# A change to a kernel

A Trainium2 kernel in raw Bass. Each change is traced through the code before it is run; then its result is given, and at the end why.

## The inputs

From the reference program:

~~~python
kernel_name = 'mk_adj_resnorm_d2_adj_512_10e2f9'
_drawn_inputs = setup_inputs
def setup_inputs(seed: int = 0):
    np.random.seed(seed)
    _w = jnp.asarray
    def _rec_inputs():
        import jax
        import jax.numpy as jnp
        _gk = jax.random.key(seed)
        x = -0.0005207 + 1.001 * jax.random.normal(jax.random.fold_in(_gk, 1), (16, 1024, 512), jnp.float32)
        _w = (1.0 + jnp.arange(1024, dtype=jnp.float32)) ** -0.5
        _w = _w / _w.mean()
        _pij = jnp.clip(0.015625 * _w[:, None] * _w[None, :], 0.0, 1.0)
        _a = jax.random.uniform(jax.random.fold_in(_gk, 2), (16, 1024, 1024)) < _pij
        _a = jnp.logical_or(_a, jnp.eye(1024, dtype=bool))
        _af = _a.astype(jnp.float32)
        adj = _af
        return x, adj
    x, adj = _rec_inputs()
    def _L0_gnn_setup():
        import jax, jax.numpy as jnp
        import numpy as np
        N = 4096
        F_IN = 512
        UNITS = 64
        HEADS = 8
        NEG_BIG = -10000000000.0
        key = jax.random.key(seed)
        ks = jax.random.split(key, 7)
        X = jax.random.normal(ks[0], (1, N, F_IN), dtype=jnp.float32)
        A = (jax.random.uniform(ks[1], (1, N, N)) < 0.008).astype(jnp.float32)
        A = jnp.maximum(A, jnp.eye(N, dtype=jnp.float32)[None])
        glorot = lambda k, shp: jax.random.uniform(k, shp, jnp.float32, -1.0, 1.0) * jnp.sqrt(6.0 / (shp[-2] + shp[-1]))
        W = glorot(ks[2], (HEADS, F_IN, UNITS))
        b = jnp.zeros((HEADS, UNITS), dtype=jnp.float32)
        a_self = glorot(ks[3], (HEADS, UNITS, 1))[..., 0]
        a_neigh = glorot(ks[4], (HEADS, UNITS, 1))[..., 0]
        return {'X': X, 'A': A, 'W': W, 'b': b, 'a_self': a_self, 'a_neigh': a_neigh}
    _L0_gnn_all = _L0_gnn_setup()
    _L0_gnn_in = {k: v for k, v in _L0_gnn_all.items() if k in ('W', 'b', 'a_self', 'a_neigh', )}
    del _L0_gnn_all
    def _L1_gnn_setup():
        import jax, jax.numpy as jnp
        import numpy as np
        EPS = 1e-06
        key = jax.random.key(seed)
        k1, k2, k3 = jax.random.split(key, 3)
        B, N, F, O = (8, 4096, 512, 512)
        x = jax.random.normal(k1, (B, N, F), dtype=jnp.float32)
        adj = jax.random.uniform(k2, (B, N, N), dtype=jnp.float32)
        W = jax.random.normal(k3, (O, 2 * F), dtype=jnp.float32) * (1.0 / np.sqrt(2 * F))
        return {'x': x, 'adj': adj, 'W': W}
    _L1_gnn_all = _L1_gnn_setup()
    _L1_gnn_in = {k: v for k, v in _L1_gnn_all.items() if k in ('W', )}
    del _L1_gnn_all
    return {
        "x": x,
        "adj": adj,
        "L0_gnn_W": _L0_gnn_in["W"],
        "L0_gnn_b": _L0_gnn_in["b"],
        "L0_gnn_a_self": _L0_gnn_in["a_self"],
        "L0_gnn_a_neigh": _L0_gnn_in["a_neigh"],
        "L1_gnn_W": _L1_gnn_in["W"],
    }
def setup_inputs(seed=0):
    import zlib
    import numpy as np
    out = dict(_drawn_inputs(seed))
    spreads = {'L0_gnn_b': (0.0, 0.1)}
    factors = {}
    for name, (base, spread) in spreads.items():
        noise = np.random.default_rng([zlib.crc32(name.encode()), seed]).standard_normal(out[name].shape)
        drawn = base * np.exp(spread * noise) if base else spread * noise
        out[name] = jnp.asarray(drawn.astype(out[name].dtype))
    for name, factor in factors.items():
        out[name] = (out[name] * factor).astype(out[name].dtype)
    return out
~~~

## The kernel

This version passes the check below. Parts that the changes do not touch are left out, as marked.

~~~python
from contextlib import ExitStack
import concourse.bass as bass
from concourse import mybir
F32 = mybir.dt.float32
F32R = mybir.dt.float32r
BF16 = mybir.dt.bfloat16
F16 = mybir.dt.float16
ALU = mybir.AluOpType
ACT = mybir.ActivationFunctionType
AX = mybir.AxisListType
P = 128
LN_EPS = 1e-5
DEG_EPS = 1e-6
SLOPE = 0.2
STEP = 2.0 ** 100
X1_SCALE = 2.0 ** 11
MASK_SLOTS = 6
STEP_SLOTS = 3
PARTS = 3
class Signal:
    def __init__(self, sem, per_batch):
        self.sem, self.per_batch = sem, per_batch
    def wait(self, engine, batch, count):
        assert 0 < count <= self.per_batch
        engine.wait_ge(self.sem, batch * self.per_batch + count)
def gat_sage_kernel(nc, x, adj, gat_w, gat_b, gat_self, gat_neigh, sage_w, out):
    B, N, D = x.shape
    H, _, U = gat_w.shape
    T = N // P
    KC = D // P
    HALF = T // 2
    U1 = U + 1
    HU = H * U
    SC = 2 * H
    BANK = 512
# ... lines 36 to 47 stand in the diff
        def sem(name):
            return ctx.enter_context(nc.semaphore(name))
        ident = sb("ident", [P, P], F32)
# ... lines 51 to 54 left out
        bias_bc = sb("bias_bc", [P, HU], F32)
# ... lines 56 to 62 left out
        xs = sb("xs", [P, T, D], F32)
# ... lines 64 to 66 left out
        def head_buffer(k):
            return pool32[:, k * 2 * T * U1:(k + 1) * 2 * T * U1].rearrange("p (k t u) -> p k t u", k=2, t=T)
        val32 = head_buffer(0)
        weighted = head_buffer(1).rearrange("p k t u -> p (k t u)").rearrange("p (t k u) -> p t k u", k=2, u=U1)
        feat = sb("feat", [P, T, H, U1], F32)
        trh = sb("trh", [P, KC, HALF * P], F32R)
        trl = sb("trl", [P, KC, HALF * P], F32R)
# ... lines 74 to 83 left out
        val = sb("val", [P, 2, PARTS, 2, T, U1], BF16)
# ... lines 85 to 89 left out
        dn = sb("dn", [P, T, H], F32)
        ts = sb("ts", [P, T, H], F32)
        ts_lo = sb("ts_lo", [P, T, H], F32)
        ts_hi = sb("ts_hi", [P, T, H], F32)
        key_w = sb("key_w", [P, 2, T, H], F32)
        qry_w = sb("qry_w", [P, 2, T, H], F32)
        rden = sb("rden", [P, T, H], F32)
# ... lines 97 to 110 stand in the diff
        y_out = mask32[:, 2 * D:4 * D].rearrange("p (s d) -> p s d", s=2)
        w_raw = feat[:, 0:4, :, :].rearrange("p a b c -> p (a b c)")[:, 0:KC * HU].rearrange(
            "p (c n) -> p c n", c=KC)
# ... lines 114 to 116 left out
        sage_raw = xs[:, :, :].rearrange("p t d -> p (t d)").rearrange("p (c f) -> p c f", c=KC)
        pick32 = o2s[0:48, 0, 0:H]
        bank = [ctx.enter_context(nc.psum_tensor(f"bank{k}", [P, BANK], F32)) for k in range(6)]
        pair = ctx.enter_context(nc.psum_tensor("pair", [P, 2 * BANK], F32))
        bank += [pair[:, 0:BANK], pair[:, BANK:2 * BANK]]
        w_in = [sem(f"w_in{k}") for k in range(4)]
        pool_const, consts = sem("pool_const"), sem("consts")
# ... lines 124 to 128 left out
        def signal(name, per_batch):
            return Signal(sem(name), per_batch)
# ... lines 131 to 136 left out
        ft_ps = signal("ft_ps", T)
        ft_sb = signal("ft_sb", T)
# ... lines 139 to 147 left out
        weights = signal("weights", 4)
        chain = signal("chain", CHAIN)
        sb_ps = signal("sb_ps", H)
# ... lines 151 to 165 stand in the diff
        last_head_ok = signal("last_head_ok", 1)
# ... lines 167 to 178 stand in the diff
        agg_ps = signal("agg_ps", 2 * KC)
        aggt_hi = signal("aggt_hi", 2 * KC)
        aggt_lo = signal("aggt_lo", 2 * KC)
        x1t_ps = signal("x1t_ps", T)
        x1t_hi = signal("x1t_hi", T)
        x1t_lo = signal("x1t_lo", T)
        o1_ps = signal("o1_ps", T)
        o2_ps = signal("o2_ps", T)
# ... lines 187 to 200 stand in the diff
        block = ctx.enter_context(nc.Block())
        @block.sync
        def _(sp):
            for c in range(KC):
                sp.dma_start(w_raw[:, c, :].rearrange("p (h u) -> p h u", h=H),
                             gat_w[:, col(c), :].rearrange("h p u -> p h u")).then_inc(w_in[0], 16)
            sp.dma_start(a_bc[:, 0, :], rows(gat_self)).then_inc(w_in[1], 16)
            sp.dma_start(a_bc[:, 1, :], rows(gat_neigh)).then_inc(w_in[1], 16)
            sp.dma_start(bias_bc[:, :], rows(gat_b)).then_inc(w_in[2], 16)
            sp.dma_start(sage_raw, sage_w.rearrange("(c p) f -> p c f", p=P)).then_inc(w_in[3], 16)
            sp.sem_inc(y_stored[0], 16)
            sp.sem_inc(y_stored[1], 16)
            def load_x(b, t):
                sp.dma_start(xs[:, t, :], x[b, t * P:(t + 1) * P, :]).then_inc(x_in[t].sem, 16)
# ... lines 215 to 243 left out
        def _(pool):
# ... lines 245 to 247 left out
            pool.affine_select(out=ident[:], in_=ident[:], compare_op=ALU.not_equal, fill=1.0, base=0,
                               pattern=[[-1, P]], channel_multiplier=1).then_inc(consts, 1)
# ... lines 250 to 253 left out
                pool.wait_ge(pool_const, 3 if base == 0 else 4)
            pool.tensor_copy(pick[:], pick32).then_inc(consts, 1)
            pool.wait_ge(consts, 1)
# ... lines 257 to 269 stand in the diff
                pool.tensor_tensor(feat[:, :, h, :], weighted[:, :, 0, :], weighted[:, :, 1, :],
# ... lines 271 to 296 stand in the diff
                act.activation(o, i, ACT.Copy, scale=scale).then_inc(s, 1)
# ... lines 298 to 314 stand in the diff
                    if t == HALF:
                        sc_ps.wait(act, b, 1)
                    if t >= HALF:
                        ft_ps.wait(act, b, t - HALF + 1)
                    copy(trh[:, :, col(t % HALF)], bank[t % 2][:].rearrange("p (k n) -> p k n", k=KC), xt_hi.sem)
                def cast_adj(t):
                    act.wait_ge(a_in[t % 2], b * (16 * T // 2) + 16 * (t // 2) + 16)
# ... lines 322 to 330 stand in the diff
                    copy(sc_row[:, half], bank[6][0:SC, :], sc_f32.sem)
                    copy(sc_hl[0:SC, half], bank[6][0:SC, :], sc_hi.sem)
                def self_scores(h):
# ... lines 334 to 336 left out
                    copy(s_bc[:], pair[:], sb_sb.sem)
                    sb_sb.wait(act, b, h + 1)
                def make_step(g):
                    h, jt = divmod(g, T)
                    if g >= STEP_SLOTS:
# ... lines 342 to 372 stand in the diff
                    for jt in range(T):
                        g = h * T + jt
                        if g >= 3:
                            make_step(g)
                        if jt == 3 and h + 1 < H:
                            value_p0(b, h + 1)
# ... lines 379 to 384 stand in the diff
                    x1t_ps.wait(act, b, t + 1)
                    if t >= 1:
# ... lines 387 to 400 stand in the diff
                        copy(trh[:, f, :], bank[AGG_BANKS[half][f]][:], aggt_hi.sem)
                def by_degree(t):
                    if t == 0:
                        rdeg_ok.wait(act, b, 1)
                    o2_ps.wait(act, b, t + 1)
                    if t >= 2:
# ... lines 407 to 415 stand in the diff
                    by_degree(t)
                    if t == HALF - 1:
                        agg_high(1)
# ... lines 419 to 424 left out
        def _(dve):
            dve.wait_ge(w_in[0], 16 * KC)
            dve.tensor_copy(w0h[:], w_raw).then_inc(w_ready, 1)
            dve.wait_ge(w_ready, 1)
            dve.tensor_tensor(w0l[:], w_raw, w0h[:].bitcast(F32), ALU.subtract).then_inc(w_ready, 1)
            dve.wait_ge(w_in[1], 32)
            dve.wait_ge(consts, N_CONST)
            n = 0
            for c in range(KC):
                for k in range(2):
                    dve.tensor_tensor(prod[:, 0], w_raw[:, c, :], a_bc[:, k, :], ALU.mult).then_inc(wa_step, 1)
                    dve.wait_ge(wa_step, n + 1)
                    dve.tensor_reduce(wa32[:, c, k * H:(k + 1) * H], prod[:, 0].rearrange("p (h u) -> p h u", h=H),
                                      AX.X, ALU.add).then_inc(wa_step, 1)
# ... lines 439 to 442 left out
            dve.tensor_tensor(wal, wa32[:], wah.bitcast(F32),
                              ALU.subtract).then_inc(w_ready, 1)
            for c in range(2 * KC):
# ... lines 446 to 461 stand in the diff
                for k in range(GROUPS):
                    q0, q1 = k * QPB, min(T, (k + 1) * QPB)
                    sums_ps.wait(dve, b, h * GROUPS + k + 1)
                    dve.tensor_tensor(
                        weighted[:, q0:q1], bank[3 * (h % 2) + k][:, 0:(q1 - q0) * 2 * U1].rearrange(
# ... lines 467 to 472 stand in the diff
                    ins.then_inc(chain.sem, 1)
                    steps[0] += 1
                def linked():
                    chain.wait(dve, b, steps[0])
                link(dve.memset(feat[:, :, :, U:U1], 1.0))
                def x_low(t):
                    xt_hi.wait(dve, b, t + 1)
                    c = t % HALF
                    dve.tensor_tensor(trl[:, :, col(c)], bank[t % 2][:].rearrange("p (k n) -> p k n", k=KC),
                                      trh[:, :, col(c)].bitcast(F32), ALU.subtract).then_inc(xt_lo.sem, 1)
                def adj_rows(t):
                    at_ps.wait(dve, b, t + 1)
                    dve.tensor_copy(adj_t[:, :, col(t)],
                                    bank[2 + t % 2][:].bitcast(BF16).rearrange("p (k n) -> p k n", k=T)).then_inc(
                        at_sb.sem, 1)
                def score_low(i):
                    half = slice(i * HALF * P, (i + 1) * HALF * P)
# ... lines 490 to 513 stand in the diff
                n_of = nmax[:, H:SC].unsqueeze(1).broadcast_to([P, T, H])
                dve.tensor_tensor(dn[:], sc_nat[:, :, H:SC], n_of, ALU.subtract).then_inc(weights_in.sem, 1)
                link(dve.tensor_tensor(ts[:], sc_nat[:, :, 0:H], n_of, ALU.add))
                dve.tensor_scalar(n_step[:], sc_nat[:, :, H:SC], STEP, None, ALU.mult).then_inc(weights_in.sem, 1)
# ... lines 518 to 527 stand in the diff
                    if g >= MASK_SLOTS:
                        h0, j0 = divmod(g - MASK_SLOTS, T)
# ... lines 530 to 532 left out
                            mask_used.wait(dve, b, h0 * (T - 1) + j0 + 1)
                    dve.tensor_tensor(mask[:, 0, g % MASK_SLOTS], step[:, g % STEP_SLOTS], adj_t[:, jt, :],
# ... lines 535 to 588 stand in the diff
                    link(dve.bn_stats(stats[:, t % 2], xs[:, t, :]))
# ... lines 590 to 614 stand in the diff
                    s = t % 2
                    if t >= 2:
                        y_ok.wait(dve, b, t - 1)
                    o2_sb.wait(dve, b, t + 1)
                    dve.tensor_tensor(z[:, s], bank[O1_BANKS[s]][:], o2s[:, s], ALU.add).then_inc(o_sum.sem, 1)
                    o_sum.wait(dve, b, t + 1)
                    dve.scalar_tensor_tensor(out=z[:, s], in0=z[:, s], scalar=0.0, in1=xs[:, t, :],
                                             op0=ALU.max, op1=ALU.add).then_inc(res_ok.sem, 1)
                    res_ok.wait(dve, b, t + 1)
# ... lines 624 to 632 stand in the diff
                    link(dve.reciprocal(rs1[:, s:s + 1], sd1[:, s:s + 1]))
                    linked()
                    dve.wait_ge(y_stored[s], b * (16 * T // 2) + 16 * (t // 2) + 16)
                    dve.tensor_scalar(y_out[:, s], z[:, s], mv1[:, s, 0:1], rs1[:, s:s + 1],
                                      ALU.subtract, ALU.mult).then_inc(y_ok.sem, 1)
                def agg_low(half):
                    for f in range(KC):
                        aggt_hi.wait(dve, b, half * KC + f + 1)
                        dve.tensor_tensor(trl[:, f, :], bank[AGG_BANKS[half][f]][:], trh[:, f, :].bitcast(F32),
                                          ALU.subtract).then_inc(aggt_lo.sem, 1)
                agg_low(0)
                x1t_low(1)
                for t in range(T):
                    if t == HALF - 1:
# ... lines 647 to 655 left out
        def _(pe):
            def mm(o, l, r, start, stop):
                return pe.matmul(o, l, r, start=start, stop=stop, skip_group_check=True)
            pe.wait_ge(consts, 1)
            pe.wait_ge(w_in[3], 16)
            for f in range(2 * KC):
                if f >= 2:
                    pe.wait_ge(w1_lo, f - 1)
                for c in range(KC):
                    ins = pe.transpose(bank[f % 2][:, col(c)], sage_raw[:, c, f * P:(f + 1) * P], ident[:])
# ... lines 666 to 668 left out
            pe.wait_ge(consts, N_CONST)
            def split_product(o, lh, ll, rh, rl, first=True, last=True):
                n = len(lh)
                for k in range(n):
                    for i, (a, c) in enumerate(((lh[k], rh[k]), (lh[k], rl[k]), (ll[k], rh[k]))):
                        ins = mm(o, a, c, first and k == 0 and i == 0, last and k == n - 1 and i == 2)
                return ins
            with pe.Fori(0, B) as b:
                def features(t):
                    xt_lo.wait(pe, b, t + 1)
                    if t >= 2:
                        ft_sb.wait(pe, b, t - 1)
                    c = t % HALF
                    split_product(bank[4 + t % 2][:], [trh[:, k, col(c)] for k in range(KC)],
                                  [trl[:, k, col(c)] for k in range(KC)], [w0h[:, k, :] for k in range(KC)],
                                  [w0l[:, k, :] for k in range(KC)]).then_inc(ft_ps.sem, 1)
                def scores(i):
                    xt_lo.wait(pe, b, (i + 1) * HALF)
                    if i == 1:
                        sc_f32.wait(pe, b, 1)
                        sc_lo.wait(pe, b, 1)
                    split_product(bank[6][:], [wah_wide[:, k * SC:k * SC + P] for k in range(KC)],
                                  [wal_wide[:, k * SC:k * SC + P] for k in range(KC)],
                                  [trh[:, k, :] for k in range(KC)],
                                  [trl[:, k, :] for k in range(KC)]).then_inc(sc_ps.sem, 1)
                def turn_x(t):
                    x_in[t].wait(pe, b, 16)
                    if t >= 2:
                        xt_lo.wait(pe, b, t - 1)
                    for k in range(KC):
                        ins = pe.transpose(bank[t % 2][:, col(k)], xs[:, t, col(k)], ident[:])
                    ins.then_inc(xt_ps.sem, 1)
                def turn_adj(t):
                    adj_cast.wait(pe, b, t + 1)
                    if t >= 2:
                        at_sb.wait(pe, b, t - 1)
                    for jt in range(T):
# ... lines 706 to 735 stand in the diff
                        weights_in.wait(pe, b, 4)
                    else:
                        sb_sb.wait(pe, b, h)
                    for i in range(2):
# ... lines 740 to 758 stand in the diff
                            for kind in range(2):
                                at = (2 * i + kind) * U1
                                for part in range(PARTS):
                                    ins = mm(bank[3 * (h % 2) + k][:, at:at + U1],
                                             mask[:, kind, g % MASK_SLOTS, col(q)],
                                             val[:, h % 2, part, kind, jt, :],
# ... lines 765 to 772 left out
                    if h == H - 1:
                        sb_sb.wait(pe, b, H)
                        for q in range(T):
                            for jt in range(T):
                                ins = mm(bank[7][:, q:q + 1], adj_t[:, jt, col(q)], ones_bf[:], jt == 0, jt == T - 1)
                        ins.then_inc(deg_ps.sem, 1)
                def aggregate(half, f, jt):
                    for i, r in enumerate((x1h, x1l)):
                        ins = mm(bank[AGG_BANKS[half][f]][:], r[:, jt, col(f)],
                                 adj_t[:, jt, half * HALF * P:(half + 1) * HALF * P],
# ... lines 783 to 785 left out
                def turn_x1(t):
                    if t >= 1:
                        x1t_lo.wait(pe, b, t)
                    for k in range(KC):
                        ins = pe.transpose(bank[5][:, col(k)], xs[:, t, col(k)], ident[:])
                    ins.then_inc(x1t_ps.sem, 1)
                def own(t):
# ... lines 793 to 795 left out
                    split_product(bank[O1_BANKS[t % 2]][:], [x1t_h[:, k, :] for k in range(KC)],
                                  [x1t_l[:, k, :] for k in range(KC)], [w1h[:, k, :] for k in range(KC)],
                                  [w1l[:, k, :] for k in range(KC)]).then_inc(o1_ps.sem, 1)
                def neighbours(t):
                    aggt_lo.wait(pe, b, (t // HALF + 1) * KC)
                    if t >= 1:
                        o2_sb.wait(pe, b, t)
                    c = t % HALF
                    split_product(bank[2][:], [trh[:, k, col(c)] for k in range(KC)],
                                  [trl[:, k, col(c)] for k in range(KC)], [w1h[:, KC + k, :] for k in range(KC)],
                                  [w1l[:, KC + k, :] for k in range(KC)]).then_inc(o2_ps.sem, 1)
                for jt in range(T):
# ... lines 808 to 813 stand in the diff
                        turn_x1(0)
                    if jt == 4:
# ... lines 816 to 844 left out
~~~

## The check

Each version is built for the chip and then run in the instruction-level simulator with its race detector on. The run must end, and the outputs must be finite and agree with the reference within bounds. A version can fail by a data race, a semaphore race, a deadlock, NaN or inf, wrong values, a read of memory that it has not written, or a refusal by the build. The simulator fills memory that was never written with NaN and refuses most reads of bytes that still belong to an earlier tile. The race detector takes semaphore waits and drains, with what follows from them, as order. Queue order serves between TensorE's matmuls and transposes, except in the row-tile case below; on another engine it does not order a compute instruction's write after an earlier compute instruction's read, whatever the distance. It also counts as data races, when nothing orders them, two engines on one PSUM bank and 32-partition quadrant, reads included; two matmuls from different row tiles of one tiling mode into one bank and quadrant; and two Pool instructions in which different Q7 cores both read or both write the same 16 partitions, the cores being counted from each operand's start partition. A wait on an engine's compute instruction covers its earlier compute instructions. Most reads of SBUF or PSUM bytes last written under another tensor's name are refused, padding included.

## Change 1, to the kernel above

~~~diff
--- before.py
+++ after.py
@@ -36,12 +36,17 @@
     TPB = BANK // P
     QPB = 3
     GROUPS = (T + QPB - 1) // QPB
-    POOL_KEYS = (1, 4, 6)
-    NPOOL = len(POOL_KEYS)
-    NDVE = T - NPOOL
+    lower_by, made = {}, [0, 0]
+    for h in range(H):
+        for jt in range(T):
+            by_pool = jt in (1, 4) or (jt == 6 and h < H - 1)
+            made[by_pool] += 1
+            lower_by[h, jt] = by_pool, made[by_pool]
+    NDVE, NPOOL = made
     AGG_BANKS = ((0, 1, 2, 6), (7, 3, 0, 1))
     O1_BANKS = (4, 6)
-    CHAIN = 5 + 5 * T
+    FIRST, SECOND = slice(0, HALF), slice(HALF, T)
+    CHAIN = 5 + 4 * T
     with ExitStack() as ctx:
         def sb(name, shape, dt):
             return ctx.enter_context(nc.sbuf_tensor(name, shape, dt))
@@ -97,14 +102,14 @@
         z = s_bc[:, :].rearrange("p (s d) -> p s d", s=2)
         stats = sb("stats", [P, 2, 6], F32)
         mv = sb("mv", [P, T, 2], F32)
-        ve = sb("ve", [P, T], F32)
         sd = sb("sd", [P, T], F32)
         rs = sb("rs", [P, T], F32)
         mv1 = sb("mv1", [P, 2, 2], F32)
-        ve1 = sb("ve1", [P, 2], F32)
         sd1 = sb("sd1", [P, 2], F32)
         rs1 = sb("rs1", [P, 2], F32)
         degc = sb("degc", [P, T], F32)
+        eps = sb("eps", [P, 2], F32)
+        nb = sb("nb", [P, T], F32)
         rdeg = sb("rdeg", [P, T], F32)
         mask32 = mask[:, :, :, :].rearrange("p k s n -> p (k s n)").bitcast(F32)
         o2s = mask32[:, 0:2 * D].rearrange("p (s d) -> p s d", s=2)
@@ -151,15 +156,15 @@
         sb_sb = signal("sb_sb", H)
         stepped = signal("stepped", H * T)
         mask1 = signal("mask1", H * T)
-        mask2_dve = signal("mask2_dve", H * NDVE)
-        mask2_pool = signal("mask2_pool", H * NPOOL)
+        mask2_dve = signal("mask2_dve", NDVE)
+        mask2_pool = signal("mask2_pool", NPOOL)
         mask_used = signal("mask_used", H * (T - 1))
         val_f32 = signal("val_f32", 2 * H)
-        val_p0 = signal("val_p0", H)
-        val_rest0 = signal("val_rest0", 1)
+        val_p0 = signal("val_p0", H + 1)
+        val_rest0 = signal("val_rest0", 2)
         val_rest = signal("val_rest", H - 1)
-        val_p1 = signal("val_p1", H)
-        val_p2 = signal("val_p2", H)
+        val_p1 = signal("val_p1", H + 1)
+        val_p2 = signal("val_p2", H + 1)
         sums_ps = signal("sums_ps", H * GROUPS)
         weighted_ok = signal("weighted_ok", H * GROUPS)
         head_ok = signal("head_ok", H - 1)
@@ -167,12 +172,12 @@
         deg_ps = signal("deg_ps", 1)
         deg_max = signal("deg_max", 1)
         rdeg_ok = signal("rdeg_ok", 1)
-        ln0_att = signal("ln0_att", T)
-        ln0_bias = signal("ln0_bias", T)
+        rden_ok = signal("rden_ok", 1)
+        ln0_norm = signal("ln0_norm", T)
         ln0_sum = signal("ln0_sum", T)
         ln0_mv = signal("ln0_mv", T)
-        ln0_ve = signal("ln0_ve", T)
         ln0_sd = signal("ln0_sd", T)
+        ln0_nb = signal("ln0_nb", T)
         x1_ok = signal("x1_ok", T)
         x1_hi = signal("x1_hi", T)
         x1_lo = signal("x1_lo", T)
@@ -187,14 +192,14 @@
         o2_sb = signal("o2_sb", T)
         o_sum = signal("o_sum", T)
         res_ok = signal("res_ok", T)
-        ln1_ve = signal("ln1_ve", T)
+        ln1_mv = signal("ln1_mv", T)
         ln1_sd = signal("ln1_sd", T)
         y_ok = signal("y_ok", T)
         def rows(v):
             return v.rearrange("h u -> (h u)").partition_broadcast(P)
         def col(c):
             return slice(c * P, (c + 1) * P)
-        N_CONST = 8
+        N_CONST = 10
         turnstile = sem("turnstile")
         def stand(engine):
             engine.sem_inc(turnstile, 1)
@@ -257,13 +262,14 @@
             pool.tensor_copy(ident_bf[:], ident[:]).then_inc(consts, 1)
             pool.memset(ones16[:], 1.0).then_inc(consts, 1)
             pool.memset(ones_bf[:], 1.0).then_inc(consts, 1)
+            pool.memset(eps[:, 0:1], LN_EPS / X1_SCALE ** 2).then_inc(consts, 1)
+            pool.memset(eps[:, 1:2], LN_EPS * X1_SCALE ** 2).then_inc(consts, 1)
             pool.memset(sc_hl[:].bitcast(F32), 0.0).then_inc(consts, 1)
             pool.memset(wah_wide[:].bitcast(F32), 0.0).then_inc(consts, 1)
             pool.memset(wal_wide[:].bitcast(F32), 0.0).then_inc(consts, 1)
-            pool.wait_ge(w_in[2], 16)
             def value_rest(b, h):
                 val_f32.wait(pool, b, 2 * h + 2)
-                val_p0.wait(pool, b, h + 1)
+                val_p0.wait(pool, b, h + 2)
                 pool.tensor_tensor(val32, val32, val[:, h % 2, 0], ALU.subtract).then_inc(val_rest.sem, 1)
             def add_branches(b, h):
                 weighted_ok.wait(pool, b, (h + 1) * GROUPS)
@@ -271,26 +277,37 @@
                                    ALU.add).then_inc(head_ok.sem, 1)
             with pool.Fori(0, B) as b:
                 for h in range(H):
-                    for i, jt in enumerate(POOL_KEYS):
+                    for jt in range(T):
+                        by_pool, _ = lower_by[h, jt]
+                        if not by_pool:
+                            continue
                         g = h * T + jt
                         mask1.wait(pool, b, g + 1)
                         pool.tensor_tensor(mask[:, 1, g % MASK_SLOTS], adj_t[:, jt, :],
                                            mask[:, 0, g % MASK_SLOTS],
                                            ALU.subtract).then_inc(mask2_pool.sem, 1)
-                        if i == 0 and h + 1 < H:
+                        if jt == 1 and h + 1 < H:
                             value_rest(b, h + 1)
-                        if i == 1 and h >= 1:
+                        if jt == 4 and h >= 1:
                             add_branches(b, h - 1)
+                def norm(t):
+                    if t >= 2:
+                        ln0_sum.wait(pool, b, t - 1)
+                    pool.tensor_tensor(z[:, t % 2].rearrange("p (h u) -> p h u", h=H), feat[:, t, :, 0:U],
+                                       rden[:, t, :].unsqueeze(2).broadcast_to([P, H, U]),
+                                       ALU.mult).then_inc(ln0_norm.sem, 1)
                 def x1_low(t):
                     x1_hi.wait(pool, b, t + 1)
                     pool.tensor_tensor(x1l[:, t, :], xs[:, t, :], x1h[:, t, :], ALU.subtract).then_inc(x1_lo.sem, 1)
+                rden_ok.wait(pool, b, 1)
+                last_head_ok.wait(pool, b, 1)
+                ln0_norm.wait(pool, b, 1)
+                norm(1)
+                norm(2)
                 for t in range(T):
-                    ln0_att.wait(pool, b, t + 1)
-                    pool.tensor_tensor(z[:, t % 2], z[:, t % 2], bias_bc[:], ALU.add).then_inc(ln0_bias.sem, 1)
-                    if t >= 2:
-                        x1_low(t - 2)
-                x1_low(T - 2)
-                x1_low(T - 1)
+                    x1_low(t)
+                    if t + 3 < T:
+                        norm(t + 3)
         @block.scalar
         def _(act):
             def copy(o, i, s, scale=1.0):
@@ -298,17 +315,17 @@
             for c in range(2 * KC):
                 act.wait_ge(w1_ps, c + 1)
                 copy(w1h[:, c, :], bank[c % 2][:], w1_hi)
-            def value_p0(b, h):
-                val_f32.wait(act, b, 2 * h + 2)
+            def value_p0(b, h, tiles=slice(0, T)):
+                val_f32.wait(act, b, 2 * h + (1 if tiles.stop == HALF else 2))
                 if h >= 2:
                     sums_ps.wait(act, b, (h - 1) * GROUPS)
-                copy(val[:, h % 2, 0], val32, val_p0.sem)
-            def value_p1(b, h):
+                copy(val[:, h % 2, 0, :, tiles], val32[:, :, tiles], val_p0.sem)
+            def value_p1(b, h, tiles=slice(0, T)):
                 if h == 0:
-                    val_rest0.wait(act, b, 1)
+                    val_rest0.wait(act, b, 1 if tiles.stop == HALF else 2)
                 else:
                     val_rest.wait(act, b, h)
-                copy(val[:, h % 2, 1], val32, val_p1.sem)
+                copy(val[:, h % 2, 1, :, tiles], val32[:, :, tiles], val_p1.sem)
             with act.Fori(0, B) as b:
                 def x_high(t):
                     xt_ps.wait(act, b, t + 1)
@@ -322,9 +339,6 @@
                     if t >= 2:
                         at_ps.wait(act, b, t - 1)
                     copy(adj_bf[:, t % 2], adj_nat[:, t % 2], adj_cast.sem)
-                def feature_rows(t):
-                    ft_ps.wait(act, b, t + 1)
-                    copy(feat[:, t, :, 0:U], bank[4 + t % 2][:].rearrange("p (h u) -> p h u", h=H), ft_sb.sem)
                 def score_rows(i):
                     sc_ps.wait(act, b, i + 1)
                     half = slice(i * HALF * P, (i + 1) * HALF * P)
@@ -342,31 +356,39 @@
                         mask1.wait(act, b, g - STEP_SLOTS + 1)
                     act.activation(step[:, g % STEP_SLOTS], s_bc[:], ACT.Relu, scale=STEP,
                                    bias=n_step[:, jt, h:h + 1]).then_inc(stepped.sem, 1)
-                for t in range(T):
-                    x_high(t)
-                    if t < 6:
-                        cast_adj(t)
-                    if 1 <= t <= HALF:
-                        feature_rows(t - 1)
-                    if t == HALF - 1:
-                        score_rows(0)
-                score_rows(1)
-                feature_rows(HALF)
-                cast_adj(6)
-                feature_rows(HALF + 1)
-                cast_adj(7)
-                for o, a, k in ((key_w[:, 0], dn, 1.0), (key_w[:, 1], dn, SLOPE),
-                                (qry_w[:, 0], ts_lo, 1.0 - SLOPE), (qry_w[:, 1], ts_hi, SLOPE - 1.0)):
+                def weight_exp(o, a, k):
                     weights_in.wait(act, b, 4)
                     act.activation(o, a[:], ACT.Exp, scale=k).then_inc(weights.sem, 1)
+                cast_adj(0)
+                cast_adj(1)
+                x_high(0)
+                cast_adj(2)
+                x_high(1)
+                x_high(2)
+                cast_adj(3)
+                x_high(3)
+                cast_adj(4)
+                x_high(4)
+                x_high(5)
+                score_rows(0)
+                x_high(6)
+                x_high(7)
+                cast_adj(5)
+                score_rows(1)
+                cast_adj(6)
+                cast_adj(7)
+                weight_exp(key_w[:, 0], dn, 1.0)
+                weight_exp(key_w[:, 1], dn, SLOPE)
+                value_p0(b, 0, FIRST)
+                weight_exp(qry_w[:, 0], ts_lo, 1.0 - SLOPE)
+                weight_exp(qry_w[:, 1], ts_hi, SLOPE - 1.0)
                 self_scores(0)
+                value_p1(b, 0, FIRST)
                 make_step(0)
-                feature_rows(HALF + 2)
                 make_step(1)
-                feature_rows(HALF + 3)
+                value_p0(b, 0, SECOND)
                 make_step(2)
-                value_p0(b, 0)
-                value_p1(b, 0)
+                value_p1(b, 0, SECOND)
                 for h in range(H):
                     if h >= 1:
                         self_scores(h)
@@ -379,6 +401,9 @@
                         if jt == 5 and h + 1 < H:
                             value_p1(b, h + 1)
                 def x1_high(t):
+                    ln0_nb.wait(act, b, t + 1)
+                    act.activation(xs[:, t, :], xs[:, t, :], ACT.Identity, bias=nb[:, t:t + 1],
+                                   scale=rs[:, t:t + 1]).then_inc(x1_ok.sem, 1)
                     x1_ok.wait(act, b, t + 1)
                     copy(x1h[:, t, :], xs[:, t, :], x1_hi.sem)
                 def x1t_high(t):
@@ -387,14 +412,12 @@
                         o1_ps.wait(act, b, t)
                     copy(x1t_h[:], bank[5][:].rearrange("p (k n) -> p k n", k=KC), x1t_hi.sem)
                 for t in range(T):
-                    ln0_ve.wait(act, b, t + 1)
-                    act.activation(sd[:, t:t + 1], ve[:, t:t + 1], ACT.Sqrt,
+                    ln0_mv.wait(act, b, t + 1)
+                    act.activation(sd[:, t:t + 1], mv[:, t, 1:2], ACT.Sqrt, bias=eps[:, 0:1],
                                    scale=1.0 / X1_SCALE ** 2).then_inc(ln0_sd.sem, 1)
-                    if t >= 1:
-                        x1_high(t - 1)
+                    x1_high(t)
                     if t == 3:
                         x1t_high(0)
-                x1_high(T - 1)
                 def agg_high(half):
                     for f in range(KC):
                         agg_ps.wait(act, b, half * KC + f + 1)
@@ -407,9 +430,9 @@
                         o_sum.wait(act, b, t - 1)
                     copy(o2s[:, t % 2], bank[2][:], o2_sb.sem, rdeg[:, t:t + 1])
                 def ln1_root(t):
-                    ln1_ve.wait(act, b, t + 1)
-                    act.activation(sd1[:, t % 2:t % 2 + 1], ve1[:, t % 2:t % 2 + 1],
-                                   ACT.Sqrt).then_inc(ln1_sd.sem, 1)
+                    ln1_mv.wait(act, b, t + 1)
+                    act.activation(sd1[:, t % 2:t % 2 + 1], mv1[:, t % 2, 1:2], ACT.Sqrt,
+                                   bias=eps[:, 1:2]).then_inc(ln1_sd.sem, 1)
                 agg_high(0)
                 x1t_high(1)
                 for t in range(T):
@@ -446,16 +469,24 @@
                 dve.wait_ge(w1_hi, c + 1)
                 dve.tensor_tensor(w1l[:, c, :], bank[c % 2][:], w1h[:, c, :].bitcast(F32),
                                   ALU.subtract).then_inc(w1_lo, 1)
-            def value_f32(b, h):
+            def value_f32(b, h, tiles):
                 if h >= 1:
-                    val_p2.wait(dve, b, h)
-                for k in range(2):
-                    dve.tensor_tensor(val32[:, k], feat[:, :, h, :],
-                                      key_w[:, k, :, h:h + 1].to_broadcast([P, T, U1]),
-                                      ALU.mult).then_inc(val_f32.sem, 1)
-            def value_p2(b, h):
-                val_p1.wait(dve, b, h + 1)
-                dve.tensor_tensor(val[:, h % 2, 2], val32, val[:, h % 2, 1], ALU.subtract).then_inc(val_p2.sem, 1)
+                    val_p2.wait(dve, b, h + 1)
+                dve.tensor_tensor(val32[:, :, tiles], feat[:, tiles, h, :].unsqueeze(1).broadcast_to([P, 2, HALF, U1]),
+                                  key_w[:, :, tiles, h:h + 1].to_broadcast([P, 2, HALF, U1]),
+                                  ALU.mult).then_inc(val_f32.sem, 1)
+            def value_rest0(b, tiles):
+                count = 1 if tiles.stop == HALF else 2
+                val_p0.wait(dve, b, count)
+                val_f32.wait(dve, b, count)
+                dve.tensor_tensor(val32[:, :, tiles], val32[:, :, tiles], val[:, 0, 0, :, tiles],
+                                  ALU.subtract).then_inc(val_rest0.sem, 1)
+            def value_p2(b, h, tiles=slice(0, T)):
+                if h == 0:
+                    val_rest0.wait(dve, b, 1 if tiles.stop == HALF else 2)
+                val_p1.wait(dve, b, 1 if tiles.stop == HALF else h + 2)
+                dve.tensor_tensor(val[:, h % 2, 2, :, tiles], val32[:, :, tiles], val[:, h % 2, 1, :, tiles],
+                                  ALU.subtract).then_inc(val_p2.sem, 1)
             def weigh_sums(b, h):
                 if h >= 1:
                     head_ok.wait(dve, b, h)
@@ -467,6 +498,7 @@
                             "p (q k u) -> p q k u", k=2, u=U1),
                         qry_w[:, :, q0:q1, h:h + 1].rearrange("p k q o -> p q k o").to_broadcast(
                             [P, q1 - q0, 2, U1]), ALU.mult).then_inc(weighted_ok.sem, 1)
+            dve.wait_ge(w_in[2], 16)
             with dve.Fori(0, B) as b:
                 steps = [0]
                 def link(ins):
@@ -490,24 +522,42 @@
                     sc_hi.wait(dve, b, i + 1)
                     dve.tensor_tensor(sc_hl[32:32 + SC, half], bank[6][0:SC, :],
                                       sc_hl[0:SC, half].bitcast(F32), ALU.subtract).then_inc(sc_lo.sem, 1)
-                for t in range(T):
-                    x_low(t)
-                    if t <= HALF:
-                        adj_rows(t)
-                    if t == HALF - 1:
-                        score_low(0)
-                score_low(1)
+                def feature_rows(t):
+                    ft_ps.wait(dve, b, t + 1)
+                    dve.tensor_tensor(feat[:, t, :, 0:U], bank[4 + t % 2][:].rearrange("p (h u) -> p h u", h=H),
+                                      bias_bc[:].rearrange("p (h u) -> p h u", h=H), ALU.add).then_inc(ft_sb.sem, 1)
+                adj_rows(0)
+                x_low(0)
+                adj_rows(1)
+                x_low(1)
+                x_low(2)
+                adj_rows(2)
+                feature_rows(0)
+                x_low(3)
+                adj_rows(3)
+                feature_rows(1)
+                adj_rows(4)
+                feature_rows(2)
+                x_low(4)
+                x_low(5)
+                score_low(0)
+                feature_rows(3)
+                x_low(6)
+                x_low(7)
+                feature_rows(4)
                 sc_f32.wait(dve, b, 2)
                 link(dve.tensor_reduce(nmax16[:], sc_row[:], AX.X, ALU.max))
+                score_low(1)
                 linked()
                 dve.tensor_scalar(diag16[:], ident[0:SC, 0:SC], nmax16[:, 0:1], None,
                                   ALU.mult).then_inc(diag_ok.sem, 1)
-                adj_rows(HALF + 1)
                 nat_ps.wait(dve, b, 1)
                 dve.tensor_copy(sc_nat[:], bank[7][:, 0:T * SC].rearrange("p (t s) -> p t s", t=T)).then_inc(
                     nat_sb.sem, 1)
+                feature_rows(5)
+                adj_rows(5)
+                adj_rows(6)
                 nat_sb.wait(dve, b, 1)
-                adj_rows(HALF + 2)
                 max_ps.wait(dve, b, 1)
                 link(dve.tensor_copy(nmax[:], bank[6][:, 0:SC]))
                 linked()
@@ -518,10 +568,15 @@
                 linked()
                 dve.tensor_scalar(ts_lo[:], ts[:], 0.0, None, ALU.min).then_inc(weights_in.sem, 1)
                 dve.tensor_scalar(ts_hi[:], ts[:], 0.0, None, ALU.max).then_inc(weights_in.sem, 1)
-                adj_rows(T - 1)
+                adj_rows(7)
                 for s in range(2):
                     dve.wait_ge(y_stored[s], b * (16 * T // 2) + 16)
                 at_sb.wait(dve, b, T)
+                ft_sb.wait(dve, b, HALF)
+                weights.wait(dve, b, 2)
+                value_f32(b, 0, FIRST)
+                feature_rows(6)
+                value_rest0(b, FIRST)
                 def mask_upper(g):
                     h, jt = divmod(g, T)
                     stepped.wait(dve, b, g + 1)
@@ -535,54 +590,49 @@
                                       ALU.min).then_inc(mask1.sem, 1)
                 def mask_lower(g):
                     h, jt = divmod(g, T)
-                    if jt not in POOL_KEYS:
+                    if not lower_by[h, jt][0]:
                         mask1.wait(dve, b, g + 1)
                         dve.tensor_tensor(mask[:, 1, g % MASK_SLOTS], adj_t[:, jt, :], mask[:, 0, g % MASK_SLOTS],
                                           ALU.subtract).then_inc(mask2_dve.sem, 1)
                 mask_upper(0)
+                value_p2(b, 0, FIRST)
+                mask_lower(0)
+                feature_rows(7)
                 mask_upper(1)
-                mask_lower(0)
                 ft_sb.wait(dve, b, T)
-                weights.wait(dve, b, 4)
-                value_f32(b, 0)
+                value_f32(b, 0, SECOND)
                 mask_upper(2)
-                val_p0.wait(dve, b, 1)
-                val_f32.wait(dve, b, 2)
-                dve.tensor_tensor(val32, val32, val[:, 0, 0], ALU.subtract).then_inc(val_rest0.sem, 1)
+                value_rest0(b, SECOND)
                 mask_lower(2)
-                val_rest0.wait(dve, b, 1)
-                value_p2(b, 0)
+                value_p2(b, 0, SECOND)
                 for g in range(3, H * T):
                     h, jt = divmod(g, T)
                     mask_upper(g)
                     if g >= 4:
                         mask_lower(g - 1)
                     if jt == (0 if h else 3) and h + 1 < H:
-                        value_f32(b, h + 1)
+                        value_f32(b, h + 1, FIRST)
+                        value_f32(b, h + 1, SECOND)
                     if jt == 2 and h >= 1:
                         weigh_sums(b, h - 1)
                     if jt == 6 and h + 1 < H:
                         value_p2(b, h + 1)
                 mask_lower(H * T - 1)
-                deg_ps.wait(dve, b, 1)
-                dve.tensor_scalar(degc[:], bank[7][:, 0:T], DEG_EPS, None, ALU.max).then_inc(deg_max.sem, 1)
-                deg_max.wait(dve, b, 1)
-                dve.reciprocal(rdeg[:], degc[:]).then_inc(rdeg_ok.sem, 1)
+                head_ok.wait(dve, b, H - 1)
+                link(dve.reciprocal(rden[:, :, 0:H - 1].unsqueeze(3), feat[:, :, 0:H - 1, U:U1]))
                 weigh_sums(b, H - 1)
                 weighted_ok.wait(dve, b, H * GROUPS)
                 dve.tensor_tensor(feat[:, :, H - 1, :], weighted[:, :, 0, :], weighted[:, :, 1, :],
                                   ALU.add).then_inc(last_head_ok.sem, 1)
                 last_head_ok.wait(dve, b, 1)
-                link(dve.reciprocal(rden[:].unsqueeze(3), feat[:, :, :, U:U1]))
+                dve.reciprocal(rden[:, :, H - 1:H].unsqueeze(3), feat[:, :, H - 1:H, U:U1]).then_inc(rden_ok.sem, 1)
                 linked()
-                def ln0_norm(t):
-                    if t >= 2:
-                        ln0_sum.wait(dve, b, t - 1)
-                    dve.tensor_tensor(z[:, t % 2].rearrange("p (h u) -> p h u", h=H), feat[:, t, :, 0:U],
-                                      rden[:, t, :].unsqueeze(2).broadcast_to([P, H, U]),
-                                      ALU.mult).then_inc(ln0_att.sem, 1)
+                rden_ok.wait(dve, b, 1)
+                dve.tensor_tensor(z[:, 0].rearrange("p (h u) -> p h u", h=H), feat[:, 0, :, 0:U],
+                                  rden[:, 0, :].unsqueeze(2).broadcast_to([P, H, U]),
+                                  ALU.mult).then_inc(ln0_norm.sem, 1)
                 def ln0_stats(t):
-                    ln0_bias.wait(dve, b, t + 1)
+                    ln0_norm.wait(dve, b, t + 1)
                     dve.scalar_tensor_tensor(out=xs[:, t, :], in0=z[:, t % 2], scalar=0.0, in1=xs[:, t, :],
                                              op0=ALU.max, op1=ALU.add).then_inc(ln0_sum.sem, 1)
                     ln0_sum.wait(dve, b, t + 1)
@@ -590,25 +640,24 @@
                     linked()
                     stand(dve)
                     dve.bn_aggr(mv[:, t, :], stats[:, t % 2]).then_inc(ln0_mv.sem, 1)
-                    ln0_mv.wait(dve, b, t + 1)
-                    dve.tensor_scalar(ve[:, t:t + 1], mv[:, t, 1:2], LN_EPS, None, ALU.add).then_inc(ln0_ve.sem, 1)
-                def ln0_end(t):
+                def ln0_factors(t):
                     ln0_sd.wait(dve, b, t + 1)
                     link(dve.reciprocal(rs[:, t:t + 1], sd[:, t:t + 1]))
                     linked()
-                    dve.tensor_scalar(xs[:, t, :], xs[:, t, :], mv[:, t, 0:1], rs[:, t:t + 1],
-                                      ALU.subtract, ALU.mult).then_inc(x1_ok.sem, 1)
+                    dve.scalar_tensor_tensor(out=nb[:, t:t + 1], in0=mv[:, t, 0:1], scalar=-1.0, in1=rs[:, t:t + 1],
+                                             op0=ALU.mult, op1=ALU.mult).then_inc(ln0_nb.sem, 1)
                 def x1t_low(t):
                     x1t_hi.wait(dve, b, t + 1)
                     dve.tensor_tensor(x1t_l[:], bank[5][:].rearrange("p (k n) -> p k n", k=KC),
                                       x1t_h[:].bitcast(F32), ALU.subtract).then_inc(x1t_lo.sem, 1)
-                ln0_norm(0)
-                ln0_norm(1)
                 for t in range(T):
                     ln0_stats(t)
-                    if t + 2 < T:
-                        ln0_norm(t + 2)
-                    ln0_end(t)
+                    ln0_factors(t)
+                    if t == 0:
+                        deg_ps.wait(dve, b, 1)
+                        dve.tensor_scalar(degc[:], bank[7][:, 0:T], DEG_EPS, None, ALU.max).then_inc(deg_max.sem, 1)
+                        deg_max.wait(dve, b, 1)
+                        dve.reciprocal(rdeg[:], degc[:]).then_inc(rdeg_ok.sem, 1)
                     if t == 4:
                         x1t_low(0)
                 def ln1(t):
@@ -624,9 +673,7 @@
                     link(dve.bn_stats(stats[:, s], z[:, s]))
                     linked()
                     stand(dve)
-                    link(dve.bn_aggr(mv1[:, s], stats[:, s]))
-                    linked()
-                    dve.tensor_scalar(ve1[:, s:s + 1], mv1[:, s, 1:2], LN_EPS * X1_SCALE ** 2, None, ALU.add).then_inc(ln1_ve.sem, 1)
+                    dve.bn_aggr(mv1[:, s], stats[:, s]).then_inc(ln1_mv.sem, 1)
                 def ln1_end(t):
                     s = t % 2
                     ln1_sd.wait(dve, b, t + 1)
@@ -706,30 +753,39 @@
                         ins = pe.transpose(bank[2 + t % 2][:].bitcast(BF16)[:, col(jt)], adj_bf[:, t % 2, col(jt)],
                                            ident_bf[:])
                     ins.then_inc(at_ps.sem, 1)
-                for t in range(T):
-                    turn_x(t)
-                    if t <= HALF:
-                        turn_adj(t)
-                    if 1 <= t < HALF:
-                        features(t - 1)
-                    if t == HALF - 1:
-                        scores(0)
-                    if t == HALF:
-                        features(HALF - 1)
+                turn_adj(0)
+                turn_x(0)
+                turn_adj(1)
+                turn_x(1)
+                turn_x(2)
+                turn_adj(2)
+                features(0)
+                turn_x(3)
+                turn_adj(3)
+                features(1)
+                turn_x(4)
+                turn_adj(4)
+                features(2)
+                turn_x(5)
+                scores(0)
+                features(3)
+                turn_x(6)
+                turn_x(7)
+                features(4)
                 scores(1)
-                features(HALF)
-                turn_adj(HALF + 1)
+                features(5)
                 sc_f32.wait(pe, b, 2)
                 stand(pe)
                 for t in range(T):
                     ins = pe.transpose(bank[7][:, t * SC:(t + 1) * SC], sc_row[:, col(t)], ident[0:SC, 0:SC])
                 ins.then_inc(nat_ps.sem, 1)
-                features(HALF + 1)
-                turn_adj(HALF + 2)
+                turn_adj(5)
+                turn_adj(6)
                 diag_ok.wait(pe, b, 1)
                 sc_lo.wait(pe, b, 2)
                 mm(bank[6][:, 0:SC], ones16[:], diag16[:], True, True).then_inc(max_ps.sem, 1)
-                turn_adj(HALF + 3)
+                turn_adj(7)
+                features(6)
                 def broadcast(h):
                     if h == 0:
                         nat_sb.wait(pe, b, 1)
@@ -740,19 +796,18 @@
                         ins = mm(bank[6 + i], pick[:, h:h + 1].to_broadcast([48, P]),
                                  sc_hl[:, i * BANK:(i + 1) * BANK], True, True)
                     ins.then_inc(sb_ps.sem, 1)
-                features(HALF + 2)
                 broadcast(0)
-                features(HALF + 3)
+                features(7)
                 for h in range(H):
-                    val_p2.wait(pe, b, h + 1)
+                    val_p2.wait(pe, b, h + 2 if h else 1)
                     if h >= 2:
                         weighted_ok.wait(pe, b, (h - 1) * GROUPS)
                     for jt in range(T):
                         g = h * T + jt
-                        if jt in POOL_KEYS:
-                            mask2_pool.wait(pe, b, h * NPOOL + POOL_KEYS.index(jt) + 1)
-                        else:
-                            mask2_dve.wait(pe, b, h * NDVE + jt - sum(k < jt for k in POOL_KEYS) + 1)
+                        if h == 0 and jt == HALF:
+                            val_p2.wait(pe, b, 2)
+                        by_pool, count = lower_by[h, jt]
+                        (mask2_pool if by_pool else mask2_dve).wait(pe, b, count)
                         mask1.wait(pe, b, g + 1)
                         for q in range(T):
                             k, i = divmod(q, QPB)
@@ -808,6 +863,8 @@
                     x1_lo.wait(pe, b, jt + 1)
                     for f in range(KC):
                         aggregate(0, f, jt)
+                    if jt == 0:
+                        deg_max.wait(pe, b, 1)
                     for f in range(2):
                         aggregate(1, f, jt)
                     if jt == 1:
~~~

### Trace

**Step 1. The hunks in order.**
- `POOL_KEYS` becomes the table `lower_by`, and key tile 6 of the last head goes to DVE. `CHAIN` is now 5 + 4T.
- `ve` and `ve1` go; `eps` and `nb` come.
- Signal sizes: `val_p0`, `val_p1`, `val_p2` are H+1 and `val_rest0` is 2. `rden_ok`, `ln0_norm`, `ln0_nb`, `ln1_mv` are new. `N_CONST` is 10.
- Pool: two `eps` memsets, `norm(t)` into `z`, and no bias add.
- ACT: `feature_rows` leaves, the front order is written out, head 0's value copies are halved, Sqrt takes a bias, and Identity normalises `xs`.
- DVE: `feature_rows` adds the bias from banks 4/5, the value work is halved, and the degree work moves into the layer-norm loop.
- PE: the front order is written out, with new waits on `val_p2` and `deg_max`.

**Step 2. Do the constants agree with the increments?** `link` runs on the `feat` memset, `nmax16`, `nmax`, `ts` and the seven-head `rden`: 5. `bn_stats` and `rs` add 2T, and `bn_stats` and `rs1` in `ln1` add 2T. The total is 5 + 4T. Two memsets on `consts` turn 8 into 10. `made[False]` is DVE, so `NDVE, NPOOL = made` is in the right order; NPOOL = 7·3 + 2 = 23 and NDVE = 41. DVE issues lower masks 0, 2, 3, 5, 7 and so on, ending 61, 62, 63, which is the table's order. No count differs.

**Step 3. Does the written-out front deadlock?** PE: adj0, x0, adj1, x1, then x2, which needs `xt_lo` 1. DVE gives it after adj_rows(0), and ACT has done cast 0, cast 1, x_high(0). adj2 needs cast 3; ACT issues cast_adj(2) after `at_ps` 1. adj4 needs cast 5, which follows x_high(3) and `at_ps` 3.

The tight trip is x_high(4), which waits for `sc_ps` 1. PE reaches scores(0) after turn_x(5), which needs `xt_lo` 4, and features(2), which needs `ft_sb` 1. DVE runs feature_rows(0) and x_low(3) before x_low(4). PE then needs `ft_sb` 2 for features(3), and feature_rows(1) precedes x_low(4). So it moves.

Later, scores(1) needs `xt_lo` 8 and `sc_lo` 1, both issued by DVE before its `sc_f32.wait(dve, b, 2)`. adj5 needs cast 6 and `at_sb` 4; adj6 needs cast 7 and `at_sb` 5; adj7 needs `at_sb` 6, and DVE's adj_rows(5) follows feature_rows(5), already fed by features(5). No cycle among these three queues. ACT's cast_adj(5) now follows x_high(7). The SP load order is left out, so whether it asks for an earlier cast before that x tile cannot be read.

**Step 4. Do the banks survive the new order?** turn_adj(0) now opens a batch and writes bank 2. Its last ACT reader was the earlier `by_degree`, before cast_adj(0) on ACT, and `adj_cast` covers it. Bank 3 was last read in agg_low(1), and `neighbours` waited for all 2·KC of `aggt_lo`. Banks 4 and 5 are read by DVE now; features(t) waits `ft_sb` t−1 before reusing one. Head 1's sums on banks 3 to 5 wait for `val_p2` 3, issued after `ft_sb.wait(dve, b, T)`. trh columns 0 to 3 are rewritten only after `sc_ps` and `ft_ps`, and x_low follows x_high. No collision appears.

**Step 5. Is folding the bias into `feat` right, and is `bias_bc` there?** The value sums carry feat + b beside a ones column, so dividing by the column returns the head plus b. Scores come from `wah_wide` and `trh`, not from `feat`. `dve.wait_ge(w_in[2], 16)` precedes the loop. One operand is PSUM and the other SBUF; the Trainium skill's PSUM page allows VectorE one PSUM tensor input. Rewriting `feat` in the next batch follows DVE's wait for all T of `ln0_norm`, so Pool's reads are over.

**Step 6. Do the halves of head 0 chain?** DVE value_f32 FIRST waits `weights` 2; ACT's two key exponentials precede its `value_p0(b, 0, FIRST)`, which waits `val_f32` 1. value_rest0 FIRST waits `val_p0` 1, ACT value_p1 FIRST waits `val_rest0` 1, value_p2 FIRST waits `val_p1` 1. Then mask_upper(1) needs step 1, issued before ACT's value_p0 SECOND; DVE issues value_f32 SECOND before mask_upper(2) asks for step 2. The ring turns.

PE enters head 0 with `val_p2` 1 and takes the second at jt = 4. Head 1 needs 3, head 7 needs 9 = H+1. value_f32(1) waits `val_p2` 2, which covers ACT's and DVE's reads of `val32`. Pool's value_rest(1) waits `val_p0` 3. The dropped `weights` 4 wait guarded `qry_w`: DVE's `stepped.wait` is on an ACT instruction behind both query exponentials, so weigh_sums is ordered.

**Step 7. Can `ln0_norm` be met by the wrong increment?** Two engines increment it. Pool waits `ln0_norm.wait(pool, b, 1)`, DVE's own increment, before norm(1), so the counts have one order. norm(2) overwrites z slot 0 after `ln0_sum` 1. norm(3) follows x1_low(0), which needs `x1_hi` 1; ACT needs `ln0_nb` 1, given before ln0_stats(1). The last norm(7) follows x1_low(4). DVE's ln0_stats(3) waits for norm(3), whose inputs are from trips 0 and 1. At ACT's t = 3, x1t_high(0) waits on PE's turn_x1(0), needing `x1_lo` 2; DVE stands at factors(4) meanwhile and owes PE nothing more. `rden` for heads 0 to 6 follows `head_ok` 7; the last head's reciprocal follows `last_head_ok`, and Pool waits `rden_ok`, which covers both.

**Step 8. Is the in-place ACT normalisation ordered?** `xs` is summed by DVE, read by bn_stats, and `linked()` completes that before `ln0_nb`. Identity gives xs·rs − mean·rs, the old value. Pool and PE read `xs` behind `x1_hi` and `x1_lo`, both after it. The Sqrt sees var/X² + eps/X² for layer 0, and var + eps·X² for layer 1: the same numbers as before. ACT reads `eps` after `ln0_mv`, and DVE had waited `N_CONST`. The Trainium skill's ScalarE page allows per-partition pointers for scale and bias.

**Step 9. What did the removed waits guard?** DVE's `ln0_mv` wait ordered `mv` and the reuse of `stats`; now `ln0_sd` does, since ACT waited `ln0_mv`. In ln1, `ln1_sd` does the same for `mv1`, and `y_ok.wait(dve, b, t - 1)` covers slot reuse.

**Step 10. Bank 7 and the degrees.** DVE reads bank 7 at t = 0, after factors(0). PE could now write it in aggregate(1, 0, 0), but `deg_max.wait(pe, b, 1)` stands just before. PE's earlier wait for `x1_lo` 1 needs only factors(0), so no cycle. aggregate(0) uses banks 0, 1, 2, 6.

**Step 11. Operands.** The halved product has three free dimensions, as the `qry_w` operand of weigh_sums has; `unsqueeze(1)` with a zero step matches [P, 2, 4, 65]. Pool's norm reads SBUF only. Two small tensors replace two of equal or similar size.

**Step 12. Weighing.** No printed line leaves an access or count open. The riskiest new access is PE's write to bank 7 beside DVE's late degree read, closed by `deg_max.wait(pe, b, 1)`. The unseen SP order leaves a small chance of deadlock. The forecast is a pass.

Verdict before the run: it passes the check (chance of passing: 85 in 100).

### Result

The version passed the check.

## Why change 1 passed

A near version failed with a data race:

~~~text
PsumBankConflict: PSUM bank conflict (core 0): PE WRITE(pair) and the earlier DVE READ(pair) both use PSUM bank 7, partitions 0-31, and nothing orders them: the earlier instruction is DVE instruction #230 and engine PE is only synchronized with DVE instructions through #229.
Prior Instruction I-2072 : DVE TensorScalarPtr wait:S[deg_ps]>=R[DVE_tmp_1300] out=[dt.float32@degc_set:[[8, 128], [1, 8]]] in=[dt.float32@pair_set+512:[[1024, 128], [1, 8]], 0.000001] op0=AluOpType.max reverse0=False op1=AluOpType.bypass reverse1=False apply_transpose=False is_tensor_scalar_addr=False is_scalar_tensor_tensor=False is_tensor_tensor_scan=False negate_second_output=False  update:S[deg_max]++1
[cut]
~~~

From that version to this one:

~~~diff
--- before.py
+++ after.py
@@ -864,4 +864,6 @@
                     for f in range(KC):
                         aggregate(0, f, jt)
+                    if jt == 0:
+                        deg_max.wait(pe, b, 1)
                     for f in range(2):
                         aggregate(1, f, jt)
~~~

The weak place is bank 7. It holds the degree sums, and `aggregate(1, 0, jt)` also writes it, since `AGG_BANKS[1]` starts with 7.

In the earlier kernel DVE read the degrees before any layer norm. PE's `x1_lo.wait(pe, b, jt + 1)` therefore covered that read through the chain back to DVE.

The change moves the read behind `ln0_factors(0)`. ACT's Identity needs only `ln0_nb`, Pool's `x1_low(0)` needs ACT, and PE needs Pool. So `x1_lo` 1 vouches for DVE only up to the `nb` write, one instruction before the degree read. `deg_max.wait(pe, b, 1)`, placed before `aggregate(1, f, 0)`, supplies the missing order.

The near version differs only by lacking that wait. Its message names the read: `TensorScalarPtr` on `pair_set+512`, max with 0.000001, updating `deg_max`, DVE #230, with PE synchronized only through #229. The PE write's id is cut; it is likely `aggregate(1, 0, 0)`, and #229 is likely the `nb` instruction.

The deciding rule is in the message and the check: two engines on one bank and quadrant need an order. The Trainium skill's PSUM page says such an overlap raises `PSUM_COLLISION` on silicon. The near version on a chip: not run.

The added wait makes no cycle, because DVE reaches the degree read without needing anything further from PE.

The trace in hindsight. The forecast was right. Step 10 decided it: it placed the late read after factors(0), named `aggregate(1, 0, 0)` as the write, and closed it with `deg_max.wait(pe, b, 1)`; the near run confirms that this line is needed. Recounted: CHAIN 5 + 4T, 41 DVE and 23 Pool lower masks, `val_p2` up to 9. Step 3 left the SP load order open, because those lines are left out; the pass settles that no deadlock arises from it in the simulator. Step 9 rests partly on `ln1` code whose call order is not fully printed.

To carry over. When a PSUM read is moved later on its engine, recheck which instruction the next writer's existing wait covers. If that wait stops short of the moved read, the writer needs a wait that covers the moved read before it touches that bank.
